# A change to a kernel

A Trainium2 kernel in raw Bass. Each change is traced through the code before it is run; then its result is given, and at the end why.

## The inputs

The reference program's inputs, by name, type and shape:

~~~text
L0_attn_x: float32 [4, 2048, 512]
L0_attn_norm_w: float32 [512]
L0_attn_in_proj_w: float32 [2320, 512]
L0_attn_conv_w: float32 [1280, 4]
L0_attn_conv_b: float32 [1280]
L0_attn_dt_bias: float32 [16]
L0_attn_A_log: float32 [16]
L0_attn_D: float32 [16]
L0_attn_gnorm_w: float32 [1024]
L0_attn_out_proj_w: float32 [512, 1024]
L0_ffn_w_router: float32 [512, 64]
L0_ffn_b_router: float32 [64]
L0_ffn_we_gate: float32 [64, 512, 256]
L0_ffn_we_up: float32 [64, 512, 256]
L0_ffn_we_down: float32 [64, 256, 512]
L0_ffn_ws_gate: float32 [512, 256]
L0_ffn_ws_up: float32 [512, 256]
L0_ffn_ws_down: float32 [256, 512]
L0_c: float32 [4, 512]
L0_wmod: float32 [512, 3072]
~~~

## The kernel

This version passes the check below. Parts that the changes do not touch are left out, as marked.

~~~python
import concourse.bass as bass
from concourse import mybir
from contextlib import ExitStack
FP32 = mybir.dt.float32
FP32R = mybir.dt.float32r
BF16 = mybir.dt.bfloat16
I32 = mybir.dt.int32
U32 = mybir.dt.uint32
ALU = mybir.AluOpType
ACT = mybir.ActivationFunctionType
AX = mybir.AxisListType
P = 128
BATCH, SEQ, DM = 4, 2048, 512
# ... lines 14 to 16 left out
KD = DM // P
DI = 1024
KI = DI // P
NH, HD = 16, 64
NE = 10
TAPS = 4
DIN = 2 * DI + 2 * P + NH
# ... lines 24 to 41 left out
NACC = 2
# ... lines 43 to 45 left out
def at_least(eng, sem, value):
    if isinstance(value, int) and value <= 0:
        return
    eng.wait_ge(sem, value)
class Order:
    def __init__(self, eng, sem, per):
        self.eng, self.sem, self.per = eng, sem, per
    def begin(self, chunk):
        self.base, self.n = chunk * self.per, 0
    def mark(self, ins):
        ins.then_inc(self.sem, 1)
        self.n += 1
        return self.n
    def wait(self, n=None):
        self.eng.wait_ge(self.sem, self.base + (self.n if n is None else n))
    def wait_apart(self, passed):
        wait_apart(self.eng, self.sem, self.base + self.n, passed)
    def end(self):
        assert self.n == self.per, (self.n, self.per)
def program(nc, x, c_t, w_mod, w_in, conv_w, conv_b, dt_bias, a_log, d_skip, norm_w, gnorm_w,
# ... lines 66 to 69 left out
    list_dram = nc.dram_tensor("list_dram", (LIST, 1), I32, kind="Internal").ap()
# ... lines 71 to 73 left out
    with ExitStack() as top:
# ... lines 75 to 78 left out
        def tile(stack, name, shape, dt=FP32):
            return stack.enter_context(nc.sbuf_tensor(name, shape, dt))
        bank = [top.enter_context(nc.psum_tensor(f"bank{i}", [P, 1024], FP32)) for i in range(4)]
        def half(i):
            return bank[i // 2][:, (i % 2) * 512:(i % 2) * 512 + 512]
        ident = tile(top, "ident", [P, P])
        tri = tile(top, "tri", [P, P])
# ... lines 86 to 90 left out
        mixer(nc, top, sem, tile, bank, half, locals())
# ... lines 92 to 97 left out
        route_tables = tables(nc, top, sem, tile, bank, half, locals())
        ff = feed_forward(nc, top, tile)
        experts(nc, top, sem, tile, bank, half, locals(), route_tables, ff)
        combine(nc, top, sem, tile, bank, half, locals(), ff)
def mixer(nc, top, sem, tile, bank, half, env):
    (x, c_t, w_mod_d, w_in_d, conv_w_d, conv_b_d, dt_bias_d, a_log_d, d_skip_d, norm_w_d,
     gnorm_w_d, w_out_d, w_router_d, b_router_d) = (env[k] for k in (
         "x", "c_t", "w_mod", "w_in", "conv_w", "conv_b", "dt_bias", "a_log", "d_skip", "norm_w",
# ... lines 106 to 109 left out
    ident, tri, tri_strict, ones, iota_e, iota_p, nbase = (env[k] for k in (
        "ident", "tri", "tri_strict", "ones", "iota_e", "iota_p", "nbase"))
    with ExitStack() as ph:
        def sb(name, shape, dt=FP32):
            return tile(ph, name, shape, dt)
        mod = sb("mod", [P, 2, 5, DM])
        w_in = sb("w_in", [P, KD, DIN])
        w_out = sb("w_out", [P, KI, DM])
        conv_w = sb("conv_w", [P, NE, TAPS])
        conv_b = sb("conv_b", [P, NE])
        dt_bias = sb("dt_bias", [P, NH])
        a_neg = sb("a_neg", [P, NH])
        d_skip = sb("d_skip", [P, NH])
        norm_w = sb("norm_w", [P, KD])
        gnorm_w = sb("gnorm_w", [P, KI])
        w_router = sb("w_router", [P, KD, EXPERTS])
# ... lines 126 to 132 stand in the diff
        tri_bf = sb("tri_bf", [P, P], BF16)
        ones_bf = sb("ones_bf", [P, P], BF16)
        s_zero = sem("s_zero")
# ... lines 136 to 138 left out
        s_const = sem("s_const")
# ... lines 140 to 144 left out
        with ExitStack() as st:
            c_in = tile(st, "c_in", [P, KD, BATCH])
            c_tanh = tile(st, "c_tanh", [P, KD, BATCH])
            c_silu = tile(st, "c_silu", [P, KD, BATCH])
            w_mod = tile(st, "w_mod_sb", [P, KD, 3, DM])
# ... lines 150 to 158 left out
            loads = [(c_in, c_t), (conv_w, conv_w_d), (conv_b, conv_b_d), (dt_bias, dt_bias_d),
                     (a_neg, a_log_d), (d_skip, d_skip_d), (norm_w, norm_w_d), (gnorm_w, gnorm_w_d),
                     (w_router, w_router_d), (b_router, b_router_d), (w_in, w_in_d), (w_out, w_out_d)]
            with nc.Block() as block:
                @block.sync
                def _(sp):
# ... lines 165 to 172 left out
                    sp.dma_start(list_dram.rearrange("(p m j) a -> p m (j a)", p=P, m=LREP),
                                 pad_id[:].unsqueeze(1).to_broadcast([P, LREP, P])).then_inc(s_list, 16)
# ... lines 175 to 183 left out
                def _(pool):
                    nc.gpsimd.memset(ident[:], 0.0).then_inc(s_const, 1)
                    nc.gpsimd.memset(tri[:], 1.0).then_inc(s_const, 1)
                    nc.gpsimd.memset(tri_strict[:], 1.0).then_inc(s_const, 1)
                    nc.gpsimd.memset(ones[:], 1.0).then_inc(s_const, 1)
                    nc.gpsimd.memset(starts[:], 1.0).then_inc(s_const, 1)
                    nc.gpsimd.memset(ends[:], 1.0).then_inc(s_const, 1)
# ... lines 191 to 197 stand in the diff
                                            base=0, pattern=[[-1, P]], channel_multiplier=1).then_inc(s_const, 1)
                    nc.gpsimd.affine_select(out=tri[:], in_=tri[:], compare_op=ALU.is_ge, fill=0.0,
                                            base=0, pattern=[[1, P]], channel_multiplier=-1).then_inc(s_const, 1)
                    nc.gpsimd.affine_select(out=tri_strict[:], in_=tri_strict[:], compare_op=ALU.is_gt, fill=0.0,
                                            base=0, pattern=[[1, P]], channel_multiplier=-1).then_inc(s_const, 1)
                    nc.gpsimd.memset(starts[:].rearrange("p (b c) -> p b c", b=BATCH)[:, :, 0:1], 0.0).then_inc(s_const, 1)
                    nc.gpsimd.memset(ends[:].rearrange("p (b c) -> p b c", b=BATCH)[:, :, CPB - 1:CPB], 0.0).then_inc(s_const, 1)
# ... lines 205 to 218 left out
                    pool.wait_ge(s_const, 16)
                    nc.gpsimd.tensor_copy(tri_bf[:], tri_strict[:]).then_inc(s_const, 1)
                @block.scalar
                def _(act):
                    act.wait_ge(s_const, 8)
                    act.dma_start(h2_dram[TOKENS:TOKENS + P, :], zeros[:]).then_inc(s_zero, 16)
                    for dram in acc_dram:
                        act.dma_start(dram.rearrange("(p n) d -> p n d", p=P),
                                      zeros[:, 0:DM].unsqueeze(1).to_broadcast([P, TOKENS // P + 1, DM])).then_inc(s_zero, 16)
# ... lines 228 to 231 left out
                    nc.scalar.mul(gnorm_w[:], gnorm_w[:], float(DI) ** 0.5).then_inc(s_act_set, 1)
                    act.wait_ge(s_act_set, 4)
                    for k in range(KD):
                        nc.scalar.activation(w_in[:, k, 0:DIN // 2], w_in[:, k, 0:DIN // 2], ACT.Copy,
# ... lines 236 to 240 left out
                def _(pe):
                    pe.wait_ge(s_mod, 2)
                    for m in range(6):
                        if m % 3 == 0:
                            pe.wait_ge(s_wmod[m // 3], 16)
                        for k in range(KD):
                            last = nc.tensor.matmul(half(m)[0:BATCH, :], c_silu[:, k, :], w_mod[:, k, m % 3, :],
                                                    start=(k == 0), stop=(k == KD - 1))
                        last.then_inc(s_pe_set, 1)
                @block.vector
                def _(dve):
# ... lines 252 to 260 left out
                    nc.vector.tensor_scalar(conv_w[:], conv_w[:], 0.5, None, ALU.mult)
                    nc.vector.tensor_scalar(conv_b[:], conv_b[:], 0.5, None, ALU.mult)
                    for k in range(KD):
                        nc.vector.tensor_scalar(w_in[:, k, DIN // 2:DIN], w_in[:, k, DIN // 2:DIN],
# ... lines 265 to 285 left out
                            dve.wait_ge(s_mod, n + 5)
                            nc.vector.tensor_tensor(row, mod_abs[:], mod_sign[:], ALU.mult).then_inc(s_mod, 1)
                            n += 6
# ... lines 289 to 294 stand in the diff
        st1 = sb("st1", [P, 6])
        mv1 = sb("mv1", [P, 2])
# ... lines 297 to 301 left out
        junk = sb("junk", [P, DI], mybir.dt.bfloat16)
        ssq = sb("ssq", [P, 1])
        rre = sb("rre", [P, 1])
# ... lines 305 to 311 stand in the diff
        sp_x = sb("sp_x", [P, NH])
        sp_a = sb("sp_a", [P, NH])
        sp_u = sb("sp_u", [P, NH])
        sp_r = sb("sp_r", [P, NH])
        sp_s = sb("sp_s", [P, NH])
        sp_q = sb("sp_q", [P, NH])
        sp_p = sb("sp_p", [P, NH])
        sp_m = sb("sp_m", [P, NH])
        dt = sb("dt", [P, NH])
# ... lines 321 to 327 stand in the diff
        x1s = sb("x1s", [P, DI])
        x2s = sb("x2s", [P, DI])
        lm = sb("lm", [P, NH * P])
        tmp_s = sb("tmp_s", [P, DI])
        y = sb("y", [P, DI])
# ... lines 333 to 344 left out
        h2_t = sb("h2_t", [P, KD, P])
# ... lines 346 to 370 left out
        list_st = [sem("list_st0"), sem("list_st1")]
        w_ld = [sem(f"w_ld{i}") for i in range(PARTS)]
# ... lines 373 to 379 stand in the diff
                 "hn2_done h2_half h2_done h2T_ps h2T_sb rt_ps rt_th sc_done picked_done rank_ps rank_done pos_done "
                 "dve_sp ln1_var ln1_rs ln2_var ln2_rs rr_var r2_var dve_e dve_f dve_b dve_t1 dve_t2 dve_l wd_done w_hi w_lo").split()
        S = {n: sem(n) for n in names}
# ... lines 383 to 387 left out
        def col(t, chunk):
            if isinstance(chunk, int):
                return t[:, chunk:chunk + 1]
            return t[:, bass.ds(chunk, 1)]
        def rows_of(dram, chunk):
# ... lines 393 to 398 stand in the diff
            return t.unsqueeze(2).to_broadcast([P, t.shape[1], w])
        def steps(eng, step, between={}):
# ... lines 401 to 411 left out
        def split_hi(act, j, i):
            act.wait_ge(w_ld[i], 16 * (j + 1))
            nc.scalar.copy(w_hi[:, i, :], w_raw[:, i, :]).then_inc(S["w_hi"], 1)
# ... lines 415 to 426 left out
        with nc.Block() as block:
# ... lines 428 to 466 left out
            def _(pool):
                def step(e, f, c, t, q, p, ws):
# ... lines 469 to 480 left out
                    if c is not None:
                        pool.wait_ge(S["x1s_done"], c + 1)
# ... lines 483 to 509 left out
                    if c is not None:
                        wait_apart(pool, S["ssq2_done"], c + 1, passed)
                        nc.gpsimd.tensor_scalar(r2e[:], ssq2[:], 4 * DI * LN_EPS, None, ALU.add).then_inc(S["r2_var"], 1)
# ... lines 513 to 532 left out
            def _(act):
                def step(e, f, c, t, q, p, ws):
                    if ws is not None:
                        split_hi(act, ws, 0)
                    if c is not None:
                        act.wait_ge(S["dt_done"], c + 1)
                        at_least(act, S["ydiag_ps"], c)
                        for hh in range(NH):
                            last = nc.scalar.activation(lm[:, hh * P:(hh + 1) * P], tri[:], ACT.Copy, scale=dta[:, hh:hh + 1])
                            if hh % 8 == 7:
                                last.then_inc(S["l_in"], 1)
                        act.wait_ge(S["xtok_ps"], c + 1)
                        at_least(act, S["x1s_done"], c)
                        at_least(act, S["yadd_done"], c)
                        nc.scalar.copy(xt[:], bank[1][:]).then_inc(S["xt_sb"], 1)
                        act.wait_ge(S["small_sb"], c + 1)
                        at_least(act, S["yoff_sb"], c)
                        at_least(act, S["x2s_done"], c)
                        nc.scalar.activation(eacs[:], acs[:], ACT.Exp).then_inc(S["exps"], 1)
                        at_least(act, S["states_ps"], c)
# ... lines 553 to 560 stand in the diff
                        nc.scalar.activation(hn2[:], x1[:, 1 - p, :], ACT.Identity, bias=nm2[:], scale=rs2[:]).then_inc(S["hn2_done"], 1)
                    if c is not None:
# ... lines 563 to 599 stand in the diff
                        nc.scalar.activation(trt[:], half(4)[:, RT:RT + EXPERTS], ACT.Tanh, scale=0.5).then_inc(S["rt_th"], 1)
                    if e is not None:
                        act.wait_ge(S["h_done"], e + 1)
                        at_least(act, S["rr_done"], e)
                        nc.scalar.activation(junk[:, 0:DM], h[:], ACT.Square, accum_out=ssq[:]).then_inc(S["ssq_done"], 1)
                    if f is not None:
                        act.wait_ge(S["dt_abs"], f + 1)
                        nc.scalar.activation(sp_u[:], sp_a[:], ACT.Exp, scale=-1.0).then_inc(S["dt_u"], 1)
# ... lines 608 to 614 stand in the diff
                        act.wait_ge(S["rr_done"], e + 1)
                        at_least(act, S["xnT_ps"], e)
                        nc.scalar.activation(xr[:], h[:], ACT.Copy, scale=rr[:]).then_inc(S["xr_done"], 1)
# ... lines 618 to 621 left out
                    if f is not None:
                        act.wait_ge(S["z_ps"], 2 * f + 1)
                        at_least(act, S["y_done"], f)
                        nc.scalar.activation(gz[:, 0:512], half(0), ACT.Tanh, scale=0.5).then_inc(S["z_th"], 1)
                    if f is not None:
                        act.wait_ge(S["z_ps"], 2 * f + 2)
                        nc.scalar.activation(gz[:, 512:1024], half(1), ACT.Tanh, scale=0.5).then_inc(S["z_th"], 1)
                    if c is not None:
                        act.wait_ge(S["yT_ps"], c + 1)
                        at_least(act, S["out_ps"], c)
                        nc.scalar.copy(y_t[:].rearrange("p k t -> p (k t)"), bank[2][:]).then_inc(S["yT_sb"], 1)
                steps(act, step)
            @block.tensor
            def _(pe):
                def step(e, f, c, t, q, p, ws):
                    if c is not None:
                        pe.wait_ge(S["xbc_done"], c + 1)
                        at_least(pe, S["rank_done"], c - 1)
                        at_least(pe, S["yadd_done"], c)
                        for i in range(KI):
                            last = nc.tensor.transpose(bank[1][:, i * P:(i + 1) * P], xbc[:, p, i, :], ident[:])
                        last.then_inc(S["xtok_ps"], 1)
                        at_least(pe, S["yT_sb"], c)
                        pe.wait_ge(S["dt_done"], c + 1)
                        nc.tensor.matmul(half(4)[:, 0:P], xbc[:, p, 8, :], xbc[:, p, 9, :], start=True, stop=True)
                        nc.tensor.transpose(half(4)[:, P:2 * P], xbc[:, p, 8, :], ident[:])
                        nc.tensor.matmul(half(4)[:, 2 * P:2 * P + NH], tri[:], dta[:], start=True, stop=True)
                        nc.tensor.matmul(half(4)[:, 2 * P + NH:2 * P + 2 * NH], ones[:], dta[:], start=True, stop=True).then_inc(S["small_ps"], 1)
                        at_least(pe, S["x1_done"], c)
                        for j in range(2):
                            if j == 1:
                                pe.wait_ge(S["xt_sb"], c + 1)
                            dst = bank[3] if j == 0 else bank[1]
                            pe.wait_ge(S["l_in"], 2 * c + j + 1)
                            for i in range(2):
                                at = j * DI + i * 512
                                last = nc.tensor.matmul(dst[:, i * 512:(i + 1) * 512], above[:], lm[:, at:at + 512], start=True, stop=True)
                            last.then_inc(S["rows_ps"], 1)
                    if f is not None:
                        pe.wait_ge(S["xr_done"], f + 1)
                        at_least(pe, S["gz_done"], 2 * f - 1)
                        for k in range(KD):
                            last = nc.tensor.transpose(half(0)[:, k * P:(k + 1) * P], xr[:, k * P:(k + 1) * P], ident[:])
# ... lines 665 to 681 stand in the diff
                        pe.wait_ge(S["h2_done"], t + 1)
                        pe.wait_ge(S["yT_sb"], t + 1)
                        for k in range(KD):
# ... lines 685 to 696 stand in the diff
                        pe.wait_ge(S["h2T_sb"], t + 1)
                        for k in range(KD):
                            last = nc.tensor.matmul(half(4)[:, RT:RT + EXPERTS], h2_t[:, k, :], w_router[:, k, :],
# ... lines 700 to 705 stand in the diff
                        for j in range(2):
# ... lines 707 to 725 stand in the diff
                        pe.wait_ge(S["y_done"], c + 1)
                        pe.wait_ge(S["state_done"], c + 1)
                        for i in range(KI):
                            last = nc.tensor.transpose(bank[2][:, i * P:(i + 1) * P], y[:, i * P:(i + 1) * P], ident[:])
# ... lines 730 to 741 left out
                        last.then_inc(S["out_ps"], 1)
                steps(pe, step)
            @block.vector
# ... lines 745 to 751 stand in the diff
                tt, ts, stt = nc.vector.tensor_tensor, nc.vector.tensor_scalar, nc.vector.scalar_tensor_tensor
                SERIES, SERIES_IN_ROUTE = 11, 9
                def softplus_series(f, n):
                    if f is None:
                        return
                    if n == 0:
                        dve.wait_ge(S["dt_u"], f + 1)
                        done = ts(sp_r[:], sp_u[:], 2.0, None, ALU.add)
                    else:
                        softplus.wait()
                    if n == 1:
                        done = nc.vector.reciprocal(sp_r[:], sp_r[:])
                    elif n == 2:
                        done = tt(sp_s[:], sp_u[:], sp_r[:], ALU.mult)
                    elif n == 3:
                        done = tt(sp_q[:], sp_s[:], sp_s[:], ALU.mult)
                    elif n == 4:
                        done = ts(sp_p[:], sp_q[:], 1.0 / 15, 1.0 / 13, ALU.mult, ALU.add)
                    elif n == 5:
                        done = tt(sp_p[:], sp_p[:], sp_q[:], ALU.mult)
                    elif n > 5:
                        done = stt(out=sp_p[:], in0=sp_p[:], scalar=1.0 / (11, 9, 7, 5, 3)[n - 6], in1=sp_q[:],
# ... lines 774 to 779 stand in the diff
                        split_lo(dve, ws, 0)
# ... lines 781 to 787 stand in the diff
                        tt(acs[:, 2 * NH:3 * NH], acs[:, NH:2 * NH], acs[:, 0:NH], ALU.subtract).then_inc(S["small_sb"], 1)
                    if c is not None:
                        dve.wait_ge(S["xt_sb"], c + 1)
                        dve.wait_ge(S["dt_done"], c + 1)
                        at_least(dve, S["x2s_done"], c)
                        tt(heads(x1s[:]), heads(xt[:]), per_head(dt[:]), ALU.mult).then_inc(S["x1s_done"], 1)
# ... lines 794 to 808 stand in the diff
                        early.mark(nc.vector.bn_stats(st1[:], xin[:, p, :]))
                        at_least(dve, S["ln1_stat"], e)
                        early.wait_apart(passed)
                        early.mark(nc.vector.bn_aggr(mv1[:], st1[:]))
                        early.wait()
                        ts(ve1[:], mv1[:, 1:2], LN_EPS, None, ALU.add).then_inc(S["ln1_var"], 1)
                        early.end()
# ... lines 816 to 839 stand in the diff
                    if c is not None:
                        dve.wait_ge(S["yoff_ps"], c + 1)
                        at_least(dve, S["yT_ps"], c)
                        at_least(dve, S["ssq2_done"], c)
                        tt(heads(y[:]), heads(bank[3][:]), per_head(eacs[:, 0:NH]), ALU.mult).then_inc(S["yoff_sb"], 1)
                        dve.wait_ge(S["states_ps"], c + 1)
                        dve.wait_ge(S["tmps_done"], c + 1)
                        tt(state[:], tmp_s[:], bank[2][:], ALU.add).then_inc(S["state_done"], 1)
                    if c is not None:
                        dve.wait_ge(S["ydiag_ps"], c + 1)
                        dve.wait_ge(S["yoff_sb"], c + 1)
                        back.mark(tt(y[:], y[:], bank[1][:], ALU.add))
                        back.wait()
                        dve.wait_ge(S["xd_done"], c + 1)
                        tt(y[:], y[:], xt[:], ALU.add).then_inc(S["yadd_done"], 1)
                        dve.wait_ge(S["yadd_done"], c + 1)
                        dve.wait_ge(S["gz_done"], 2 * c + 2)
                        tt(y[:], y[:], gz[:], ALU.mult).then_inc(S["y_done"], 1)
                    if t is not None:
                        route.begin(t)
                        dve.wait_ge(S["rt_th"], t + 1)
                        ts(sc[:], trt[:], 0.5, 0.5, ALU.mult, ALU.add).then_inc(S["sc_done"], 1)
                        dve.wait_ge(S["sc_done"], t + 1)
                        route.mark(tt(swb[:], sc[:], b_router[:], ALU.add))
# ... lines 864 to 868 left out
                        route.wait()
                        route.mark(tt(gs[:], g8[:, :, 0], g8[:, :, 1], ALU.add))
# ... lines 871 to 877 left out
                        route.wait()
                        route.mark(nc.vector.tensor_copy(gidf[:], gidx[:]))
                        series(4)
                        route.wait()
                        route.mark(tt(gcmp[:], iota_e[:, 0:GROUPS].unsqueeze(2).to_broadcast([P, GROUPS, TOPG]),
                                      gidf[:, 0:TOPG].unsqueeze(1).to_broadcast([P, GROUPS, TOPG]), ALU.is_equal))
                        route.wait()
                        route.mark(nc.vector.tensor_reduce(gmask[:], gcmp[:], AX.X, ALU.max))
                        series(5)
                        route.wait()
# ... lines 888 to 894 left out
                        route.wait()
                        ts(picked[:], msr[:], BIG, None, ALU.is_equal).then_inc(S["picked_done"], 1)
                        route.mark(stt(out=wd[:], in0=msr[:], scalar=BIG, in1=sc[:], op0=ALU.is_equal, op1=ALU.mult))
                        series(8)
                        route.wait()
                        route.mark(nc.vector.tensor_reduce(wsum[:], wd[:], AX.X, ALU.add))
                        route.end()
                    if f is not None:
                        dve.wait_ge(S["conv_th"], f + 1)
                        stt(out=xbc[:, 1 - p, :, :].rearrange("p n t -> p (n t)"), in0=xbc[:, 1 - p, :, :].rearrange("p n t -> p (n t)"),
                            scalar=1.0, in1=acc[:].rearrange("p n t -> p (n t)"), op0=ALU.add, op1=ALU.mult).then_inc(S["xbc_done"], 1)
# ... lines 906 to 908 left out
                    if t is not None:
                        place.begin(t)
                        route.wait(13)
                        place.mark(ts(winv[:], wsum[:], 1e-20, None, ALU.add))
                        place.wait()
                        place.mark(nc.vector.reciprocal(winv[:], winv[:]))
                        place.wait()
                        at_least(dve, h2_st[1 - p], 16 * (t // 2))
                        ts(h2[:, 1 - p, DM:ROW], wd[:], winv[:], 0.5 * ROUTED_SCALE, ALU.mult, ALU.mult).then_inc(S["wd_done"], 1)
                    if f is not None:
                        softplus.wait()
                        softplus.end()
                        stt(out=sp_m[:], in0=sp_p[:], scalar=1.0, in1=sp_s[:], op0=ALU.add, op1=ALU.mult)
                        ts(sp_r[:], sp_x[:], 0.0, None, ALU.max).then_inc(S["dve_sp"], 1)
                        dve.wait_ge(S["dve_sp"], 2 * f + 1)
                        stt(out=dt[:], in0=sp_m[:], scalar=2.0, in1=sp_r[:], op0=ALU.mult, op1=ALU.add).then_inc(S["dve_sp"], 1)
                        dve.wait_ge(S["dve_sp"], 2 * f + 2)
                        at_least(dve, S["rows_ps"], 2 * f)
                        tt(dta[:], dt[:], a_neg[:], ALU.mult).then_inc(S["dt_done"], 1)
# ... lines 928 to 931 left out
                    if t is not None:
                        dve.wait_ge(S["rank_ps"], t + 1)
                        place.mark(stt(out=key[:], in0=half(2)[:, 0:EXPERTS], scalar=-1.0, in1=nbase[:], op0=ALU.mult, op1=ALU.add))
                        tt(nbase[:], nbase[:], half(2)[:, EXPERTS:2 * EXPERTS], ALU.subtract).then_inc(S["rank_done"], 1)
                        at_least(dve, list_st[1 - p], 16 * TOPK * (t // 2))
                        ts(tok_id[:, 1 - p:2 - p], tok_id[:, 1 - p:2 - p], 2.0 * P, None, ALU.add)
                        place.wait()
# ... lines 939 to 941 left out
                        place.wait()
                        place.end()
                        ts(pos[:, 1 - p, :], kmax[:], -1.0, float(KEY), ALU.mult, ALU.add).then_inc(S["pos_done"], 1)
                    if ws is not None:
                        split_lo(dve, ws, 1)
                    if c is not None:
# ... lines 948 to 953 left out
                        back.wait()
                        tt(x1[:, p, :], x1[:, p, :], xg[:, p, :], ALU.add).then_inc(S["x1_done"], 1)
# ... lines 956 to 960 left out
                        back.wait()
                        back.end()
                        ts(ve2[:], mv2[:, 1:2], LN_EPS, None, ALU.add).then_inc(S["ln2_var"], 1)
                steps(dve, step)
def tables(nc, top, sem, tile, bank, half, env):
    ident, tri, ones, nbase, list_dram = (env[k] for k in ("ident", "tri", "ones", "nbase", "list_dram"))
# ... lines 967 to 971 left out
    with ExitStack() as st:
        def sb(name, shape, dt=FP32):
            return tile(st, name, shape, dt)
# ... lines 975 to 1001 left out
        with nc.Block() as block:
# ... lines 1003 to 1015 left out
            def _(dve):
                own = Order(dve, s_own, 0)
                own.begin(0)
                tt, ts = nc.vector.tensor_tensor, nc.vector.tensor_scalar
                dve.wait_ge(s_ib, 1)
                own.mark(tt(cnt[:], nbase0[:], nbase[:], ALU.subtract))
                own.wait()
                own.mark(ts(cnt_i[:], cnt[:], float(P - 1), None, ALU.add))
                own.wait()
                own.mark(nc.vector.tensor_single_scalar(blk_i[:], cnt_i[:], P.bit_length() - 1, ALU.arith_shift_right))
                own.wait()
                own.mark(ts(blk[:], blk_i[:], 1.0, None, ALU.max))
                own.wait()
                own.mark(tt(blk_d[0:E, :], blk[0:E, :], ident[0:E, 0:E], ALU.mult))
                own.wait()
# ... lines 1031 to 1033 left out
                own.wait()
                dve.wait_ge(s_ib, 2)
                ts(ge[0:E - 1, :], iota_b[0:E - 1, :], end_col[0:E - 1, :], None, ALU.is_ge).then_inc(s_blk, 1)
                nc.vector.tensor_copy(tab_end[:], half(1)[0:1, 0:E])
                own.mark(nc.vector.tensor_copy(ends[:], half(1)[:, 0:E]))
                own.wait()
# ... lines 1040 to 1042 left out
                own.wait()
                own.mark(nc.vector.tensor_reduce(e_col[:], past[:], AX.X, ALU.add))
                own.mark(tt(used[:], past[:], blk[:, 0:E - 1].unsqueeze(1).to_broadcast([P, NCOL, E - 1]), ALU.mult))
                own.wait()
                own.mark(nc.vector.tensor_reduce(b_col[:], used[:], AX.X, ALU.add))
                own.wait()
                own.mark(tt(b_col[:], iota_c[:], b_col[:], ALU.subtract))
                own.wait()
                own.mark(nc.vector.scalar_tensor_tensor(out=b_col[:], in0=e_col[:], scalar=float(SEG // P),
                                                        in1=b_col[:], op0=ALU.mult, op1=ALU.add))
                own.wait()
                ts(row[:], b_col[:], float(PADS // P), None, ALU.min).then_inc(s_row, 1)
# ... lines 1055 to 1062 left out
            def _(pe):
# ... lines 1064 to 1066 left out
                nc.tensor.matmul(half(1)[:, 0:E], bc, tri[0:E, 0:E], start=True, stop=True).then_inc(s_cum, 1)
# ... lines 1068 to 1080 left out
        last = nc.tensor.matmul(acc, a, b, start=(i == 0), stop=(i == len(terms) - 1))
    return last
def feed_forward(nc, top, tile):
    def sb(name, shape, dt=FP32):
        return tile(top, name, shape, dt)
# ... lines 1086 to 1089 left out
WSLOTS = 3
def experts(nc, top, sem, tile, bank, half, env, tab, ff):
    ident, h2_dram, acc_dram = env["ident"], env["h2_dram"], env["acc_dram"]
    hi_dram, lo_dram = env["hi_dram"], env["lo_dram"]
    SLOTS, YSLOTS = 8, 4
# ... lines 1095 to 1099 left out
    with ExitStack() as st:
        def sb(name, shape, dt=FP32):
            return tile(st, name, shape, dt)
# ... lines 1103 to 1106 left out
        w_in = [sem(f"w_in{i}") for i in range(WSLOTS)]
# ... lines 1108 to 1110 left out
        S = {n: sem("e_" + n) for n in names}
# ... lines 1112 to 1128 left out
        with nc.Block() as block:
            @block.sync
            def _(sp):
                def load(e, k):
# ... lines 1133 to 1135 left out
                    for i in range(PIECES):
                        if late:
                            sp.wait_ge(S["y_ps"], done + i)
                        for dst, dram in ((w_hi, hi_dram), (w_lo, lo_dram)):
# ... lines 1140 to 1143 left out
                            sp.dma_start(dst[:, k, piece(i)].bitcast(FP32), src).then_inc(w_in[k], 16)
                        if i == 0 and not (isinstance(e, int) and e == 0):
                            publish(e - 1, (k - 1) % WSLOTS)
                def publish(e, k):
                    sp.wait_ge(w_in[k], 32 * PIECES * (e // WSLOTS + 1))
# ... lines 1149 to 1180 left out
            def _(pe):
                def step(b, q):
# ... lines 1183 to 1201 left out
                    if valid(b):
# ... lines 1203 to 1205 left out
                        split_products(nc, half(2 + r),
                                       [lambda k, t=t: t[:, r, k * P:(k + 1) * P] for t in (x_hi, x_lo)],
                                       [lambda k, t=t: t[:, bass.ds(at_b + k * 2 * FF, 2 * FF)] for t in w_flat],
                                       KD).then_inc(S["gu_ps"], 1)
# ... lines 1210 to 1220 left out
            def _(act):
                def step(b, q):
                    nxt, prev = b + 1, b - 1
                    if valid(nxt):
# ... lines 1225 to 1227 left out
                        nc.scalar.copy(x_hi[:, r, :], half(r)).then_inc(S["xT_hi"], 1)
                    if valid(prev):
# ... lines 1230 to 1232 left out
                        nc.scalar.copy(h_hi[:, r, :], half(4 + r)[:, 0:KF * P]).then_inc(S["hT_hi"], 1)
# ... lines 1234 to 1274 left out
def combine(nc, top, sem, tile, bank, half, env, ff):
# ... lines 1276 to 1279 left out
    SLOTS = 4
    with ExitStack() as st:
        def sb(name, shape, dt=FP32):
            return tile(st, name, shape, dt)
# ... lines 1284 to 1286 left out
        acc = [sb(f"acc_c{i}", [P, SLOTS, DM]) for i in range(NACC)]
# ... lines 1288 to 1294 left out
        S = {n: sem("c_" + n) for n in names}
# ... lines 1296 to 1307 left out
        with nc.Block() as block:
# ... lines 1309 to 1333 left out
            def _(pool):
                def step(t, q):
                    prev = t - 1
                    if valid(t):
                        pool.wait_ge(a_in[q], 16 * NACC * (t // SLOTS + 1))
                        nc.gpsimd.tensor_tensor(acc[0][:, q, :], acc[0][:, q, :], acc[1][:, q, :], ALU.add).then_inc(S["joined"], 1)
                    if valid(prev):
# ... lines 1341 to 1347 left out
                        nc.gpsimd.tensor_tensor(acc[0][:, r, :], acc[0][:, r, :], gb, ALU.mult).then_inc(S["gated"], 1)
# ... lines 1349 to 1351 left out
                        nc.gpsimd.tensor_tensor(o[:, r, :], acc[0][:, r, :], x1[:, r, :], ALU.add).then_inc(S["o_done"], 1)
                steps(pool, step)
            @block.tensor
            def _(pe):
                def step(t, q):
# ... lines 1357 to 1371 left out
                    if valid(t):
# ... lines 1373 to 1375 left out
                        split_products(nc, half(2 + r),
                                       [lambda k, t=t: t[:, r, k * P:(k + 1) * P] for t in (x_hi, x_lo)],
                                       [lambda k, t=t: t[:, k * 2 * FF:(k + 1) * 2 * FF] for t in w],
                                       KD).then_inc(S["gu_ps"], 1)
# ... lines 1380 to 1390 left out
            def _(act):
                def step(t, q):
                    nxt, prev = t + 1, t - 1
                    if valid(nxt):
# ... lines 1395 to 1397 left out
                        nc.scalar.copy(x_hi[:, r, :], half(r)).then_inc(S["xT_hi"], 1)
                    if valid(prev):
# ... lines 1400 to 1402 left out
                        nc.scalar.copy(h_hi[:, r, :], half(4 + r)[:, 0:KF * P]).then_inc(S["hT_hi"], 1)
# ... lines 1404 to 1477 left out
~~~

## The check

Each version is built for the chip and then run in the instruction-level simulator with its race detector on. The run must end, and the outputs must be finite and agree with the reference within bounds. A version can fail by a data race, a semaphore race, a deadlock, NaN or inf, wrong values, a read of memory that it has not written, or a refusal by the build. The simulator fills memory that was never written with NaN and refuses most reads of bytes that still belong to an earlier tile.

## Change 1, to the kernel above

~~~diff
--- before.py
+++ after.py
@@ -126,7 +126,7 @@
         b_router = sb("b_router", [P, EXPERTS])
         starts = sb("starts", [P, NCH])
         ends = sb("ends", [P, NCH])
-        raw = sb("raw", [P, 2, NE, TAPS - 1 + P])
+        xn_t = sb("xn_t", [P, KD, TAPS - 1 + P])
         state = sb("state", [P, DI])
         tok_id = sb("tok_id", [P, 2], I32)
         zeros = sb("zeros", [P, ROW])
@@ -191,7 +191,7 @@
                     nc.gpsimd.memset(state[:], 0.0).then_inc(s_const, 1)
                     nc.gpsimd.memset(zeros[:], 0.0).then_inc(s_const, 1)
                     nc.gpsimd.memset(ones_bf[:], 1.0).then_inc(s_const, 1)
-                    nc.gpsimd.memset(raw[:], 0.0).then_inc(s_const, 1)
+                    nc.gpsimd.memset(xn_t[:], 0.0).then_inc(s_const, 1)
                     nc.gpsimd.memset(minus_half[:], -0.5).then_inc(s_const, 1)
                     pool.wait_ge(s_const, 11)
                     nc.gpsimd.affine_select(out=ident[:], in_=ident[:], compare_op=ALU.not_equal, fill=1.0,
@@ -289,6 +289,8 @@
                     dve.wait_ge(s_mod, n)
                     nc.vector.tensor_copy(mod_abs[:, 0:1], mod_row[:, 0, 0:1]).then_inc(s_setup, 1)
         RT = 3 * P
+        XGROUPS = 4
+        OLD = TAPS - 1
         passed = sem("passed")
         SH_A, SC_A, G_A, SH_B, SC_B = range(5)
         xin = sb("xin", [P, 2, DM])
@@ -305,7 +307,6 @@
         rr = sb("rr", [P, 1])
         xr = sb("xr", [P, DM])
         xg = sb("xg", [P, 2, DM])
-        xn_t = sb("xn_t", [P, KD, P])
         acc = sb("acc", [P, NE, P])
         xbc = sb("xbc", [P, 2, NE, P])
         gz = sb("gz", [P, DI])
@@ -321,7 +322,6 @@
         dta = sb("dta", [P, NH])
         xt = sb("xt", [P, DI])
         btok = sb("btok", [P, P])
-        gm = sb("gm", [P, P])
         acs = sb("acs", [P, 3 * NH])
         eacs = sb("eacs", [P, 3 * NH])
         etk = sb("etk", [P, NH])
@@ -373,7 +373,7 @@
         w_st = [sem(f"w_st{i}") for i in range(PARTS)]
         s_mod2 = sem("s_mod2")
         names = ("ln1_stat hn_done h_half h_done ssq_done rr_done xr_done xg_half xg_done "
-                 "xnT_ps xnT_sb xbc_ps raw_sb carry tap0 conv_done conv_th xbc_done dt_raw dt_abs dt_u dt_done "
+                 "xnT_ps xnT_sb xbc_ps carry tap0 taps conv_th xbc_done dt_raw dt_abs dt_u dt_done "
                  "z_ps z_th gz_done xtok_ps xt_sb small_ps small_sb exps btok_sb etk_done rows_ps l_in "
                  "l_exp m_done x1s_done x2s_done tmps_done xd_done yoff_ps yoff_sb states_ps state_done "
                  "ydiag_ps yadd_done y_done ssq2_done r2_done yT_ps yT_sb out_ps x1_done ln2_stat "
@@ -393,6 +393,10 @@
             if isinstance(chunk, int):
                 return dram[chunk * P:(chunk + 1) * P, :]
             return dram[bass.ds(chunk * P, P), :]
+        def group(g):
+            return range(3 * g, min(3 * g + 3, NE))
+        def raw_of(i):
+            return half((1, 0, 6, 7)[i // 3])[:, i % 3 * (OLD + P):(i % 3 + 1) * (OLD + P)]
         def heads(t, n=NH, w=HD):
             return t.rearrange("p (h w) -> p h w", h=n)
         def per_head(t, w=HD):
@@ -553,8 +557,8 @@
                         nc.scalar.activation(btok[:], half(4)[:, P:2 * P], ACT.Copy, scale=col(ends, c)).then_inc(S["btok_sb"], 1)
                     if f is not None:
                         act.wait_ge(S["xnT_ps"], f + 1)
-                        at_least(act, S["z_ps"], 2 * f)
-                        nc.scalar.copy(xn_t[:].rearrange("p k t -> p (k t)"), half(0)).then_inc(S["xnT_sb"], 1)
+                        act.wait_ge(S["carry"], f + 1)
+                        nc.scalar.copy(xn_t[:, :, OLD:], half(0).rearrange("p (k t) -> p k t", k=KD)).then_inc(S["xnT_sb"], 1)
                     if t is not None:
                         act.wait_ge(S["ln2_stat"], t + 1)
                         at_least(act, S["h2_done"], t)
@@ -563,37 +567,27 @@
                         for j in range(2):
                             act.wait_ge(S["rows_ps"], 2 * c + j + 1)
                             nc.scalar.activation(lm[:, j * DI:(j + 1) * DI], (bank[3] if j == 0 else bank[1])[:], ACT.Exp).then_inc(S["l_exp"], 1)
-                    def projections(g):
-                        act.wait_ge(S["xbc_ps"], 3 * f + g + 1)
-                        n = (4, 4, 2)[g]
-                        nc.scalar.copy(raw[:, 1 - p, 4 * g:4 * g + n, TAPS - 1:],
-                                       half(1 - g % 2)[:, 0:n * P].rearrange("p (n t) -> p n t", n=n)).then_inc(S["raw_sb"], 1)
                     def first_tap(g):
-                        act.wait_ge(S["raw_sb"], 3 * f + g + 1)
+                        act.wait_ge(S["xbc_ps"], XGROUPS * f + g + 1)
                         at_least(act, S["xbc_done"], f)
-                        for i in range(4 * g, min(4 * g + 4, NE)):
-                            last = nc.scalar.activation(acc[:, i, :], raw[:, 1 - p, i, 0:P], ACT.Identity,
+                        for i in group(g):
+                            last = nc.scalar.activation(acc[:, i, :], raw_of(i)[:, 0:P], ACT.Identity,
                                                         bias=conv_b[:, i:i + 1], scale=conv_w[:, i, 0:1])
                         last.then_inc(S["tap0"], 1)
                     if f is not None:
-                        act.wait_ge(S["carry"], f + 1)
-                        projections(0)
                         first_tap(0)
-                    if f is not None:
-                        projections(1)
                         first_tap(1)
                     if e is not None:
                         act.wait_ge(S["ln1_stat"], e + 1)
                         at_least(act, S["h_done"], e)
                         nc.scalar.activation(hn[:], xin[:, p, :], ACT.Identity, bias=nm1[:], scale=rs1[:]).then_inc(S["hn_done"], 1)
                     if f is not None:
-                        projections(2)
+                        first_tap(2)
+                        first_tap(3)
                     if t is not None:
                         act.wait_ge(S["h2T_ps"], t + 1)
                         at_least(act, S["rt_ps"], t)
                         nc.scalar.copy(h2_t[:].rearrange("p k t -> p (k t)"), half(5)).then_inc(S["h2T_sb"], 1)
-                    if f is not None:
-                        first_tap(2)
                     if t is not None:
                         act.wait_ge(S["rt_ps"], t + 1)
                         at_least(act, S["sc_done"], t)
@@ -608,7 +602,7 @@
                     if ws is not None:
                         split_hi(act, ws, 1)
                     if f is not None:
-                        act.wait_ge(S["conv_done"], f + 1)
+                        act.wait_ge(S["taps"], XGROUPS * (f + 1))
                         at_least(act, S["yoff_ps"], f - 1)
                         nc.scalar.activation(xbc[:, 1 - p, :, :], acc[:], ACT.Tanh).then_inc(S["conv_th"], 1)
                     if e is not None:
@@ -665,17 +659,17 @@
                         last.then_inc(S["xnT_ps"], 1)
                         pe.wait_ge(S["xnT_sb"], f + 1)
                         at_least(pe, S["gz_done"], 2 * f)
-                        for g in range(3):
-                            if g == 2:
-                                pe.wait_ge(S["raw_sb"], 3 * f + 1)
-                            for i in range((4, 4, 2)[g]):
-                                m = DI + (4 * g + i) * P
+                        for g in range(XGROUPS):
+                            if g == 2 and c is not None:
+                                pe.wait_ge(S["l_exp"], 2 * c + 1)
+                            for i in group(g):
+                                m = DI + i * P
                                 for k in range(KD):
-                                    last = nc.tensor.matmul(half(1 - g % 2)[:, i * P:(i + 1) * P], w_in[:, k, m:m + P],
+                                    last = nc.tensor.matmul(raw_of(i), w_in[:, k, m:m + P],
                                                             xn_t[:, k, :], start=(k == 0), stop=(k == KD - 1))
-                            if g == 2:
+                            if g == XGROUPS - 1:
                                 for k in range(KD):
-                                    last = nc.tensor.matmul(half(1)[:, 2 * P:2 * P + NH], xn_t[:, k, :],
+                                    last = nc.tensor.matmul(half(7)[:, 2 * P:2 * P + NH], xn_t[:, k, OLD:],
                                                             w_in[:, k, DIN - NH:DIN], start=(k == 0), stop=(k == KD - 1))
                             last.then_inc(S["xbc_ps"], 1)
                     if t is not None:
@@ -685,12 +679,6 @@
                             last = nc.tensor.transpose(half(5)[:, k * P:(k + 1) * P], h2[:, 1 - p, k * P:(k + 1) * P], ident[:])
                         last.then_inc(S["h2T_ps"], 1)
                     if c is not None:
-                        pe.wait_ge(S["l_exp"], 2 * c + 1)
-                        at_least(pe, S["state_done"], c)
-                        for j in range(2):
-                            last = nc.tensor.matmul(bank[3][:, j * 512:(j + 1) * 512], xbc[:, p, 9, :],
-                                                    state[:, j * 512:(j + 1) * 512], start=True, stop=True)
-                        last.then_inc(S["yoff_ps"], 1)
                         pe.wait_ge(S["btok_sb"], c + 1)
                         pe.wait_ge(S["small_sb"], c + 1)
                     if t is not None:
@@ -700,6 +688,13 @@
                                                     start=(k == 0), stop=(k == KD - 1))
                         last.then_inc(S["rt_ps"], 1)
                     if c is not None:
+                        pe.wait_ge(S["x1s_done"], c + 1)
+                        pe.wait_ge(S["m_done"], 2 * c + 2)
+                        for hh in range(NH):
+                            last = nc.tensor.matmul(bank[1][:, hh * HD:(hh + 1) * HD], lm[:, hh * P:(hh + 1) * P],
+                                                    x1s[:, hh * HD:(hh + 1) * HD], start=True, stop=True)
+                        last.then_inc(S["ydiag_ps"], 1)
+                    if c is not None:
                         if t is not None:
                             pe.wait_ge(S["rt_th"], t + 1)
                         pe.wait_ge(S["x2s_done"], c + 1)
@@ -707,19 +702,22 @@
                             last = nc.tensor.matmul(bank[2][:, j * 512:(j + 1) * 512], btok[:],
                                                     x2s[:, j * 512:(j + 1) * 512], start=True, stop=True)
                         last.then_inc(S["states_ps"], 1)
-                        pe.wait_ge(S["x1s_done"], c + 1)
-                        pe.wait_ge(S["m_done"], 2 * c + 2)
-                        for hh in range(NH):
-                            last = nc.tensor.matmul(bank[1][:, hh * HD:(hh + 1) * HD], lm[:, hh * P:(hh + 1) * P],
-                                                    x1s[:, hh * HD:(hh + 1) * HD], start=True, stop=True)
-                        last.then_inc(S["ydiag_ps"], 1)
+                    if c is not None:
+                        if f is None:
+                            pe.wait_ge(S["l_exp"], 2 * c + 1)
+                        else:
+                            pe.wait_ge(S["taps"], XGROUPS * (f + 1))
+                            pe.wait_ge(S["dt_raw"], f + 1)
+                        at_least(pe, S["state_done"], c)
+                        for j in range(2):
+                            last = nc.tensor.matmul(bank[3][:, j * 512:(j + 1) * 512], xbc[:, p, 9, :],
+                                                    state[:, j * 512:(j + 1) * 512], start=True, stop=True)
+                        last.then_inc(S["yoff_ps"], 1)
                     if f is not None:
                         for j in range(2):
-                            pe.wait_ge(S["raw_sb"], 3 * f + 2 + j)
-                            if j == 1:
-                                pe.wait_ge(S["dt_raw"], f + 1)
+                            pe.wait_ge(S["taps"], XGROUPS * f + 2 - j)
                             for k in range(KD):
-                                last = nc.tensor.matmul(half(j), xn_t[:, k, :], w_in[:, k, j * 512:(j + 1) * 512],
+                                last = nc.tensor.matmul(half(j), xn_t[:, k, OLD:], w_in[:, k, j * 512:(j + 1) * 512],
                                                         start=(k == 0), stop=(k == KD - 1))
                             last.then_inc(S["z_ps"], 1)
                     if c is not None:
@@ -745,7 +743,7 @@
             def _(dve):
                 early = Order(dve, S["dve_e"], 2)
                 softplus = Order(dve, S["dve_f"], 11)
-                conv = Order(dve, S["dve_l"], 4 * (TAPS - 1) - 1)
+                conv = Order(dve, S["dve_l"], 4 * (TAPS - 2))
                 back = Order(dve, S["dve_b"], 5)
                 route = Order(dve, S["dve_t1"], 13)
                 place = Order(dve, S["dve_t2"], 5)
@@ -774,6 +772,9 @@
                                    op0=ALU.add, op1=ALU.mult)
                     softplus.mark(done)
                 def step(e, f, c, t, q, p, ws):
+                    if f is not None:
+                        at_least(dve, S["z_ps"], 2 * f)
+                        ts(xn_t[:, :, 0:OLD], xn_t[:, :, P:P + OLD], col(starts, f), None, ALU.mult).then_inc(S["carry"], 1)
                     def series(n):
                         softplus_series(f, n)
                     if ws is not None:
@@ -781,7 +782,7 @@
                     if c is not None:
                         back.begin(c)
                         dve.wait_ge(S["small_ps"], c + 1)
-                        tt(gm[:], half(4)[:, 0:P], tri[:], ALU.mult)
+                        tt(half(4)[:, 0:P], half(4)[:, 0:P], tri[:], ALU.mult)
                         at_least(dve, S["exps"], c)
                         back.mark(nc.vector.tensor_copy(acs[:, 0:2 * NH], half(4)[:, 2 * P:2 * P + 2 * NH]))
                         back.wait()
@@ -794,15 +795,11 @@
                         dve.wait_ge(S["exps"], c + 1)
                         at_least(dve, S["tmps_done"], c)
                         ts(etk[:], eacs[:, NH:2 * NH], col(ends, c), None, ALU.mult).then_inc(S["etk_done"], 1)
-                    if f is not None:
-                        at_least(dve, S["raw_sb"], 3 * f)
-                        ts(raw[:, 1 - p, :, 0:TAPS - 1], raw[:, p, :, P:P + TAPS - 1], col(starts, f), None,
-                           ALU.mult).then_inc(S["carry"], 1)
                     if c is not None:
                         for j in range(2):
                             dve.wait_ge(S["l_exp"], 2 * c + j + 1)
                             tt(heads(lm[:, j * DI:(j + 1) * DI], 8, P), heads(lm[:, j * DI:(j + 1) * DI], 8, P),
-                               gm[:].unsqueeze(1).to_broadcast([P, 8, P]), ALU.mult).then_inc(S["m_done"], 1)
+                               half(4)[:, 0:P].unsqueeze(1).to_broadcast([P, 8, P]), ALU.mult).then_inc(S["m_done"], 1)
                     if e is not None:
                         early.begin(e)
                         dve.wait_ge(x_in[p], 16 * (e // 2 + 1))
@@ -816,24 +813,22 @@
                     if f is not None:
                         conv.begin(f)
                         for g in range(2):
-                            dve.wait_ge(S["raw_sb"], 3 * f + (1, 3)[g])
-                            dve.wait_ge(S["tap0"], 3 * f + (1, 3)[g])
-                            cuts = ((0, 2, 4), (4, 7, NE))[g]
                             for k in range(1, TAPS):
                                 for hf in range(2):
-                                    if k > 1:
-                                        conv.wait(2 * (TAPS - 1) * g + 2 * (k - 2) + hf + 1)
-                                    for i in range(cuts[hf], cuts[hf + 1]):
-                                        last = stt(out=acc[:, i, :], in0=raw[:, 1 - p, i, k:k + P], scalar=conv_w[:, i, k:k + 1],
+                                    if k == 1:
+                                        dve.wait_ge(S["tap0"], XGROUPS * f + 2 * g + hf + 1)
+                                    else:
+                                        conv.wait(2 * (TAPS - 2) * g + 2 * (k - 2) + hf + 1)
+                                    for i in group(2 * g + hf):
+                                        last = stt(out=acc[:, i, :], in0=raw_of(i)[:, k:k + P], scalar=conv_w[:, i, k:k + 1],
                                                    in1=acc[:, i, :], op0=ALU.mult, op1=ALU.add)
-                                    if (g, k, hf) == (1, TAPS - 1, 1):
-                                        last.then_inc(S["conv_done"], 1)
+                                    if k == TAPS - 1:
+                                        last.then_inc(S["taps"], 1)
                                     else:
                                         conv.mark(last)
-                            if g == 0:
+                            if g == 1:
                                 softplus.begin(f)
-                                dve.wait_ge(S["raw_sb"], 3 * f + 3)
-                                tt(sp_x[:], half(1)[:, 2 * P:2 * P + NH], dt_bias[:], ALU.add).then_inc(S["dt_raw"], 1)
+                                tt(sp_x[:], half(7)[:, 2 * P:2 * P + NH], dt_bias[:], ALU.add).then_inc(S["dt_raw"], 1)
                                 dve.wait_ge(S["dt_raw"], f + 1)
                                 stt(out=sp_a[:], in0=sp_x[:], scalar=-1.0, in1=sp_x[:], op0=ALU.mult, op1=ALU.max).then_inc(S["dt_abs"], 1)
                         conv.end()
~~~

### Trace

1. Hunks in diff order.
- `raw` goes; `xn_t` becomes [P, KD, 131] and takes over the zeroing memset (one `s_const` increment either way). The old `xn_t` and `gm` go.
- `XGROUPS = 4`, `OLD = 3`; semaphores `raw_sb` and `conv_done` leave, `taps` arrives.
- `raw_of(i)` places projections in half(1), half(0), half(6), half(7).
- ACT: the `xn_t` copy waits on `carry`; `projections` goes; `first_tap` reads PSUM in four groups; the tanh waits on `taps`.
- PE: four projection groups of 131 columns, dt in half(7); `yoff` moves to the end; `ydiag` moves ahead of `states`; z waits on `taps`.
- DVE: carry acts on `xn_t`; the tri mask is written in place in half(4); the `lm` multiply reads half(4); conv reads PSUM.

2. Do shapes and banks fit? Each half is 512 fp32 columns, one 2 KiB bank. Three slots of 131 columns end at 393. Group 3 is only i = 9, columns 0 to 130 of half(7), and dt sits at 256 to 271. Each `start` group finishes its k loop before the next one starts in that bank; clearing flags leaves finished data. Moving width 131 is below 512. SBUF shrinks. These close.

3. Carry. f = 0: `xn_t` is zero from the memset, so columns 128..130 may be read. For f = 5, DVE waits `z_ps` 10; PE's z of chunk 4 came after its own `xnT_sb` wait, so the columns hold chunk 4 and all PE reads of it are over. ACT waits `carry` 6 before overwriting. Source 128..130 and destination 0..2 are disjoint. Multiplying by `starts` before a linear projection gives the same as after it. `wait_ge(S["carry"], f + 1)` closes it.

4. Projection banks. Group 0 in half(1) comes after `gz_done` 2f; group 1 in half(0) after `xnT_sb` f+1, so ACT has read the transposes. Group 2 in half(6) comes after `l_exp` 2c+1, when ACT has read the row sums in bank[3]; half(7) follows in PE order. With c None nothing of a current chunk is there. z into half(0) waits `taps` 4f+2 and half(1) waits 4f+1: DVE finishes group 0 (half(1)) first, then group 1 (half(0)). The mapping matches.

5. Conv counts. `conv` is 4·2 = 8. Per g, marks are k=1 (hf 0, 1), then k=2 (hf 0, 1): 1..4, then 5..8. At g=0, k=2, hf=0 the wait is 1; at k=3 it is 3 and 4; at g=1 the offset is 4. k=3 goes to `taps`, four per chunk. `end()` holds. The `stt` has one PSUM input and one SBUF input, which the Trainium skill's PSUM page allows. DVE reads a group only after `tap0` for it, so ACT and DVE do not share a bank there. The dt read of half(7) follows DVE's wait for `tap0` 4f+4, hence ACT's last read of it.

6. `yoff` in bank[3]: with f present it waits `taps` 4(f+1) and `dt_raw` f+1, so halves 6 and 7 have been read. With f None it waits `l_exp` 2c+1. The tanh wait `yoff_ps` f-1 = c covers the reader of the older `xbc` slot. A cycle? PE `ydiag` needs `m_done`, which DVE makes before conv; conv needs only ACT taps, fed by PE projections earlier on PE's queue. `states` after it needs `x2s_done`, and its `rt_th` follows PE's own `rt_ps`. No cycle among printed lines.

7. half(4) as the mask. `tt(half(4)[:, 0:P], half(4)[:, 0:P], tri[:], ALU.mult)` is a 4-byte PSUM write with one PSUM input: legal. It precedes `small_sb`, which ACT waits on before `exps` and then `btok`, so ACT's `btok` read is apart from it. DVE's later `back.wait()` and `l_exp` waits put the mask before its use.

8. How long is half(4) now in use? The reader is `tt(heads(lm...), ..., half(4)[:, 0:P].unsqueeze(1).to_broadcast(...))`, ending at `m_done` 2c+2. Previously DVE's last read of that bank for chunk c was before `small_sb`, which PE waits on before the router matmul. `states` overwrites all of half(4), but `ydiag` now stands ahead of it and waits `m_done` 2c+2: closed.

9. The router matmul stands before `ydiag`: it writes `half(4)[:, RT:RT + EXPERTS]`, from column 384 of the same bank. Its waits are `btok_sb` c+1, `small_sb` c+1 and `h2T_sb` t+1. Does any of these imply `m_done`? `h2T_sb` is made by ACT after both `l_exp` copies. With e present ACT also passes `ln1_stat` e+1; its printed prerequisite candidate is `ln1_var`, made by DVE after the multiplies, though the producer of `ln1_stat` is left out. That probably orders full steps.

10. The drain has no such step. Slot parities fit f = e-1, c = e-2, t = e-3. With N chunks, at step N e is None, f = N-1, c = N-2, t = N-3; at step N+1 f is None too, c = N-1, t = N-2. At step N+1 ACT runs the two `l_exp` activations, then directly `h2T_sb` once `h2T_ps` is there. `l_exp` 2c+2 also releases DVE's second multiply, 1024 elements with a PSUM input. PE meanwhile takes `h2T_sb` and issues the router matmul into half(4). Nothing printed orders the two. `h2_done` t+1 depends on `hn2` of the chunk before; its maker's lines are left out, but it needs nothing of chunk c's masks.

11. Is that a fault with disjoint columns? The Trainium skill's PSUM page says two engines on one bank × quadrant at once collide even at different addresses, and reads get wrong data. Matmul and multiply both span 128 partitions. ACT's `rt_th` read of half(4) is equally unordered with the multiply. The old `small_sb` wait guarded just this pair and no longer reaches the last reader.

12. Weighing. Layout, counts, carry and z order hold. The fault is the DVE mask read of half(4) against PE's router write, surely unordered by printed lines in the drain, where the multiply is also likely still running. Wrong values or a hang would rank behind it. The forecast is a data race in the form of a PSUM bank conflict; the remaining doubt is a hidden wait in the left-out Pool lines.

Verdict before the run: it fails with a data race (chance of passing: 21 in 100).

### Result

The version failed with a data race.

~~~text
PsumBankConflict: PSUM bank conflict (core 0): PE WRITE(bank2) and the earlier DVE READ(bank2) both use PSUM bank 4, partitions 0-31, and nothing orders them: the earlier instruction is DVE instruction #6511 and engine PE is only synchronized with DVE instructions through #6507.
Prior Instruction I-34283 : DVE TensorTensor wait:S[l_exp]>=126 out=[dt.float32@lm_set+1024:[[2048, 128], [1, 1024]]] in=[dt.float32@lm_set+1024:[[2048, 128], [1, 1024]], dt.float32@bank2_set:[[1024, 128], [0, 8], [1, 128]]] op=AluOpType.mult  update:S[m_done]++1
Current Instruction I-21420 :  PE Matmult wait:S[h2T_sb]>=62 out=[dt.float32@bank2_set+384:[[1024, 128], [1, 64]]] in=[dt.float32@w_router_set:[[256, 128], [1, 64]], dt.float32@h2_t_set:[[512, 128], [1, 128]]] start_tensor_calc=True stop_tensor_calc=False tile_size=(128, 128) tile_position=(0, 0) 
~~~

## Trying a fix

Steps 9 to 11 found this fault. `l_exp` 126 is 2c+2 for c = 62 and `h2T_sb` 62 gives t = 61, so e is already absent with f = 63. The router matmul at bank2+384 needs DVE's `m_done` 2c+2 first, so that wait belongs beside `small_sb`.

~~~diff
--- before.py
+++ after.py
@@ -682,4 +682,5 @@
                         pe.wait_ge(S["btok_sb"], c + 1)
                         pe.wait_ge(S["small_sb"], c + 1)
+                        pe.wait_ge(S["m_done"], 2 * c + 2)
                     if t is not None:
                         pe.wait_ge(S["h2T_sb"], t + 1)
~~~

`m_done` 2c+2 is raised by the second mask multiply, so every DVE read of half(4) for chunk c precedes the router write, and ACT's `rt_th` read follows that write. A cycle is unlikely: the multiplies need `l_exp`, which ACT raises before `h2T_sb`, and row sums PE issued earlier. No count or space changes. The remaining doubt is a second fault behind the first, in the moved `yoff` or a left-out line. Chance of passing: 84 in 100.

The patched version passed the check.

The run confirms that the missing wait was the reported fault and that none hid behind it under this check; the patched version was not run on a chip. It is a cure. By the printed lines, moving the `ydiag` block ahead of the router matmul would give the same order, since that block waits for `m_done` 2c+2; this was not run. The forecast's "every DVE read of half(4) for chunk c" is false: `tt(state[:], tmp_s[:], bank[2][:], ALU.add)` reads it later.

## Why change 1 failed

The deciding rule is from the message and the Trainium skill's PSUM page: two engines may not use one bank and quadrant together unless ordered, even at different columns. In the passing kernel the multiplies read `gm` in SBUF, so `small_sb` followed DVE's last read of the bank ahead of the router write. On a chip, overlap would raise `PSUM_COLLISION` and mostly give wrong reads by that page; not run.

The trace in hindsight. Steps 8 to 11 decided it: the longer use of `half(4)`, the router write ahead of `ydiag`, the missing order in the drain, and the bank rule despite separate columns.

One sentence of step 8 is false as written: DVE's last read of that bank for chunk c was not before `small_sb`, since the `state` add reads it again after `states_ps`. It was the last read ahead of the router write, so the argument stands. Step 1's "`yoff` moves to the end" is false too: the block moves behind `states`, and the z matmuls and the transposes of `y` still follow it on PE. Nothing in the verdict rests on it. Step 10 follows only "step N+1", c = 63 and t = 62; the message meets the same gap one step earlier, where the `ln1_stat` route is already gone.

Step 9's "probably orders full steps" rested on the left-out maker of `ln1_stat`; a first report with `e` None agrees with it. Step 12's "hidden wait in the left-out Pool lines" was a guess, and the message settles that none orders this pair. The unordered `rt_th` read of step 11 is gone in the patched version, since `rt_ps` now follows `m_done`.

To carry over. When a change drops an SBUF copy and reads a PSUM bank in place, find the reads that now last longer and check them against every access, read or write, that another engine makes to any column of the same bank and quadrant, with the pipeline's last steps taken separately, since a wait in an absent stage may have carried the order.
